# A change to a kernel

A Trainium2 kernel in raw Bass. Each change is traced through the code before it is run; then its result is given, and at the end why.

## The inputs

The reference program's inputs, by name, type and shape:

~~~text
L0_attn_a_x: float32 [4, 1024, 128]
L0_attn_a_w_in: float32 [128, 128]
L0_attn_a_w_x: float32 [128, 96]
L0_attn_a_w_dt: float32 [64, 128]
L0_attn_a_b_dt: float32 [128]
L0_attn_a_A_log: float32 [128, 16]
L0_attn_a_Dp: float32 [128]
L0_attn_b_w_in: float32 [128, 384]
L0_attn_b_b_in: float32 [384]
L0_attn_b_w_conv: float32 [384, 1, 3]
L0_attn_b_b_conv: float32 [384]
L0_attn_b_w1: float32 [3, 64]
L0_attn_b_b1: float32 [64]
L0_attn_b_w2: float32 [64, 64]
L0_attn_b_b2: float32 [64]
L0_attn_b_w3: float32 [64, 128]
L0_attn_b_filt_bias: float32 [128]
L0_attn_b_w_out: float32 [128, 128]
L0_attn_b_b_out: float32 [128]
L0_ffn_Wr: float32 [128, 8]
L0_ffn_br: float32 [8]
L0_ffn_W1: float32 [8, 128, 128]
L0_ffn_b1: float32 [8, 128]
L0_ffn_W2: float32 [8, 128, 128]
L0_ffn_b2: float32 [8, 128]
~~~

## The kernel

This version passes the check below. Parts that the changes do not touch are left out, as marked.

~~~python
from contextlib import ExitStack
import numpy as np
import concourse.bass as bass
from concourse import mybir
F32 = mybir.dt.float32
BF16 = mybir.dt.bfloat16
I32 = mybir.dt.int32
ALU = mybir.AluOpType
ACT = mybir.ActivationFunctionType
AX = mybir.AxisListType.X
P = 128
BATCH, SEQ, D = 4, 1024, 128
TOKENS = BATCH * SEQ
TILES = TOKENS // P
BT = SEQ // P
HALF = SEQ // 2
HT = HALF // P
STATES = 16
RANK = 64
GROUP = P // STATES
GROUPS = D // GROUP
PARTS = 3
QUARTER = 32
QG = QUARTER // GROUP
EXPERTS = 8
# ... lines 26 to 28 left out
DT_MIN, DT_MAX = 0.001, 0.1
EPS = 1e-5
WIDE = D + 1
ZEROED = 16 * (3 * BATCH + 1)
C_ID, C_FLIP, C_TRI = 0, P, 2 * P
C_SEL = 3 * P
C_RED = C_SEL + QG * P
# ... lines 36 to 46 left out
        for part in range(PARTS):
# ... lines 48 to 56 left out
class Plan:
# ... lines 58 to 63 left out
    def sb(self, name, shape, dt=F32):
        return self.memory.enter_context(self.nc.sbuf_tensor(name, shape, dt))
    def dma_sem(self, name):
        return self.ctx.enter_context(self.nc.semaphore(name))
    def sem(self, owner, name):
        s = self.dma_sem(name)
        self.owned[owner].append(s)
        return s
    def sems(self, owner, names):
        return [self.sem(owner, n) for n in names.split()]
    def on(self, engine):
        return self.stages[engine].append
    def run(self):
        with self.nc.Block() as block:
            for name in self.ENGINES:
                def program(eng, name=name):
                    for s in self.owned[name]:
                        eng.sem_inc(s, CREDIT)
# ... lines 82 to 85 left out
def need(eng, sem, count):
    eng.wait_ge(sem, count + CREDIT)
def alone(plan, eng, name):
    eng.sem_inc(plan.passed[name], 1)
def bank(ps, i, n=1):
    return ps[:, i * HALF:(i + n) * HALF]
def build(nc, t):
    with ExitStack() as ctx:
        ps = ctx.enter_context(nc.psum_tensor("ps", [P, 8 * HALF], F32))
        plan = Plan(nc, ctx, ctx)
        m = {"x": plan.sb("x", [P, TOKENS]),
             "const": plan.sb("const", [P, C_END]),
             "tri": plan.sb("tri", [P, P], BF16), "ones": plan.sb("ones", [P, P], BF16),
             "neg_half": plan.sb("neg_half", [P, TILES]),
             "stats": plan.sb("stats", [P, BT, 6]), "moments": plan.sb("moments", [P, BT, 2]),
             "spread": plan.sb("spread", [P, 3, TILES]), "neg_mean": plan.sb("neg_mean", [P, 3, TILES]),
             "rstd": plan.sb("rstd", [P, 3, TILES]), "shift": plan.sb("shift", [P, 3, TILES]),
             "slots": [nc.dram_tensor(f"slots{i}", (2 * TOKENS, WIDE), F32).ap() for i in range(2)],
             "answers": nc.dram_tensor("answers", (2 * TOKENS, D), F32).ap(),
             "steps": nc.dram_tensor("steps", (P, BATCH * PARTS * SEQ), BF16).ap(),
             "taps": nc.dram_tensor("taps", (1, 4 * P), F32).ap()}
# ... lines 107 to 114 stand in the diff
        mixtures_and_conv(plan2, ps, m, t)
        plan2.run()
def project(plan, ps, m, t):
    x, const = m["x"], m["const"]
# ... lines 119 to 125 stand in the diff
    w_in_t = sb("w_in_t", [P, D])
    w_low = sb("w_low", [RANK, D])
    w_z = sb("w_z", [P, D])
    w_b, w_c = sb("w_b", [P, P]), sb("w_c", [P, P])
    stats, moments = sb("in_stats", [P, 2, HT, 6]), sb("in_moments", [P, 2, HT, 2])
# ... lines 131 to 173 stand in the diff
        act.copy(w_low[:, :], ps[0:RANK, HALF:HALF + D])
        act.copy(w_b[:, :], ps[:, 2 * HALF:2 * HALF + P])
# ... lines 176 to 206 stand in the diff
            for i in range(HT):
                dve.bn_aggr(moments[:, q, i, :], stats[:, q, i, :])
            dve.drain()
            dve.tensor_scalar(spread[:, q, :], moments[:, q, :, 1], EPS, None, ALU.add).then_inc(moments_done, 1)
        def normalize(b, q):
            need(dve, rstd_done, b * 2 + (q + 1))
            need(dve, xt_psum, b * 2 + q - 1)
            for i in range(HT):
# ... lines 215 to 241 stand in the diff
        rep = lambda a: a.rearrange("p (n o) -> p n o", o=1).broadcast_to([P, STATES, GROUP])
        pe.matmul(ps[0:RANK, HALF:HALF + D], w_x[:, 0:RANK], w_in_t[:, :], start=True, stop=True)
        pe.matmul(ps[:, 2 * HALF:2 * HALF + P], w_in_t[:, :], rep(w_x[:, RANK:RANK + STATES]), start=True, stop=True)
        pe.matmul(ps[:, 3 * HALF:3 * HALF + P], w_in_t[:, :], rep(w_x[:, RANK + STATES:]), start=True,
                  stop=True).then_inc(fold_psum, 1)
        need(pe, fold_done, 2)
        pe.matmul(ps[:, 4 * HALF:4 * HALF + D], w_low[:, :], w_dt[:, :], start=True, stop=True).then_inc(fold_psum, 1)
        need(pe, fold_done, 3)
        def transpose(b, q):
            need(pe, xn_ready, b * 2 + (q + 1))
            need(pe, xt_ready, b * 2 + q - 1)
            for i in range(HT):
                last = pe.transpose(ps[:, q * HALF + i * P:q * HALF + (i + 1) * P], xn[:, q, i * D:(i + 1) * D], ident)
            last.then_inc(xt_psum, 1)
        def products(b, q):
            need(pe, xt_ready, b * 2 + (q + 1))
            for w, at, full, taken in ((w_z, 2, z_psum, z_taken), (w_in, 3, u_psum, u_taken),
# ... lines 259 to 362 stand in the diff
LAG = 7
LAST_SUM = (GROUPS - 1 + LAG) % GROUPS
def before(u, same):
    j = u - 1
    while not same(j % GROUPS):
        j -= 1
    return j
def upto(u, on_dve):
    mine = [v for v in range(GROUPS) if (v in ON_DVE) == on_dve]
    return (u // GROUPS) * len(mine) + sum(1 for v in mine if v <= u % GROUPS)
def scan(plan, ps, m, t):
    x, const, u_all = m["x"], m["const"], m["u"]
    inp, c_rows, sel, red, stack = m["inp"], m["c_rows"], m["sel"], m["red"], m["stack"]
# ... lines 376 to 383 stand in the diff
    prod_pool = plan.sem("gpsimd", "prod_pool")
    n_dve, n_pool = len(ON_DVE), GROUPS - len(ON_DVE)
    group = lambda u: QG * (u % QUARTERS) + u // QUARTERS
    slot = lambda u: bank(ps, 2 * SLOTS[u], 2)
# ... lines 388 to 396 stand in the diff
            need(pe, scanned, b * GROUPS + before(u, lambda v: SLOTS[v] == SLOTS[u]) + 1)
            g = group(u)
            for q in range(2):
                last = pe.matmul(bank(ps, 2 * SLOTS[u] + q), sel[0:PARTS * QUARTER, (g % QG) * P:(g % QG + 1) * P],
                                 stack[:, g // QG, bass.ds(b * SEQ + q * HALF, HALF)], start=True, stop=True)
            last.then_inc(dt_psum, 1)
        def state_sum(b, r):
            need_products(pe, b, QUARTERS * r + QUARTERS - 1)
            if r == 0:
                need(pe, x_added, b)
            for q in range(2):
                for c in range(QUARTERS):
                    last = pe.matmul(ps[c * QUARTER:(c + 1) * QUARTER, (6 + q) * HALF:(7 + q) * HALF],
                                     red[:, r * QUARTER:(r + 1) * QUARTER],
                                     h[:, (QUARTERS * r + c) * SEQ + q * HALF:(QUARTERS * r + c) * SEQ + (q + 1) * HALF],
                                     start=r == 0, stop=r == QG - 1)
            last.then_inc(summed, 1)
        def back_to_tokens(b):
            need(pe, y_taken, b + 1)
            for i in range(BT):
                last = pe.transpose(ps[:, 6 * HALF + i * P:6 * HALF + (i + 1) * P], y_t[:, i * P:(i + 1) * P], ident)
            last.then_inc(y_psum, 1)
# ... lines 419 to 426 left out
        for b in range(BATCH):
            pe.wait_ge(m["stacked"][b], 16 * PARTS)
# ... lines 429 to 437 left out
    def _(act):
        act.activation(warm[:, :], m["bias_p"][:, 0:1], ACT.Exp)
        with act.Fori(0, BATCH) as b:
            for u in range(GROUPS):
                need(act, dt_psum, b * GROUPS + (u + 1))
                act.activation(slot(u), slot(u), ACT.Exp, scale=m["scale_p"][:, group(u):group(u) + 1],
                               bias=m["bias_p"][:, group(u):group(u) + 1]).then_inc(decay_ready, 1)
    def multiply(eng, done, b, u):
# ... lines 446 to 448 left out
        eng.tensor_tensor(h[:, u * SEQ:(u + 1) * SEQ], h[:, u * SEQ:(u + 1) * SEQ], c_rows[:, bass.ds(b * SEQ, SEQ)],
                          ALU.mult).then_inc(done, 1)
    @plan.on("vector")
    def _(dve):
# ... lines 453 to 457 left out
        def add_to_x(b):
            need(dve, y_psum, b + 1)
            cols = bass.ds(b * SEQ, SEQ)
# ... lines 461 to 481 left out
    def _(pool):
        with pool.Fori(0, BATCH) as b:
            for u in range(GROUPS):
                if u not in ON_DVE:
                    multiply(pool, prod_pool, b, u)
def late_memory(plan, m, t):
    sb = plan.sb
    for name, shape, dt in (
            ("w_r", [P, EXPERTS], F32), ("b_r", [P, EXPERTS], F32), ("b1", [P, EXPERTS], F32), ("b2", [P, EXPERTS * D], F32),
            ("rx", [P, 2, SEQ], F32), ("rx_t", [P, 2, SEQ], F32), ("gated", [P, 2, BT, WIDE], F32), ("back", [P, BATCH, SEQ], F32),
            ("logit", [P, BT, EXPERTS], F32), ("top", [P, BT], F32), ("below", [P, 2, BT, EXPERTS], F32),
            ("prob", [P, 2, BT, EXPERTS], F32), ("ranked", [P, BT, EXPERTS], F32), ("first", [P, 2, BT], F32),
            ("onehot", [P, 2, BT, EXPERTS], BF16), ("own", [P, EXPERTS], F32), ("prior", [P, 2, EXPERTS], BF16),
# ... lines 495 to 502 left out
    def _(sp):
        for dst, src in ((m["w_r"], t["f_Wr"]), (m["b_r"], t["f_br"].rearrange("(o e) -> o e", o=1).broadcast_to([P, EXPERTS])),
                         (m["b1"], t["f_b1_t"]),
                         (m["b2"], t["f_b2"].rearrange("(o e) d -> o (e d)", o=1).broadcast_to([P, EXPERTS * D]))):
            sp.dma_start(dst[:, :], src).then_inc(m["router_in"], 16)
def statistics(dve, m, use, b):
    tiles = bass.ds(b * BT, BT) if not isinstance(b, int) else slice(b * BT, (b + 1) * BT)
    for i in range(BT):
        dve.bn_stats(m["stats"][:, i, :], m["x"][:, bass.ds(b * SEQ + i * D, D)])
    dve.drain()
    for i in range(BT):
        dve.bn_aggr(m["moments"][:, i, :], m["stats"][:, i, :])
    dve.drain()
    dve.tensor_scalar(m["spread"][:, use, tiles], m["moments"][:, :, 1], EPS, None, ALU.add)
    return dve.tensor_scalar(m["neg_mean"][:, use, tiles], m["moments"][:, :, 0], -1.0, None, ALU.mult)
def deviations(pool, m, use, first, rows, chained, count):
    tiles = slice(first * BT, (first + rows) * BT)
    pool.tensor_tensor(m["rstd"][:, use, tiles], m["spread"][:, use, tiles], m["neg_half"][:, 0:rows * BT],
                       ALU.pow).then_inc(chained, 1)
    need(pool, chained, count)
    return pool.tensor_tensor(m["shift"][:, use, tiles], m["neg_mean"][:, use, tiles], m["rstd"][:, use, tiles], ALU.mult)
class Router:
    TRANSPOSED, LOGITS, COUNTS = 0, 6, 7
    def __init__(self, plan, ps, m, tr):
        self.plan, self.ps, self.m, self.tr = plan, ps, m, tr
        self.moments = plan.sem("vector", "r_moments")
        self.rstd = plan.sem("gpsimd", "r_rstd")
# ... lines 530 to 536 left out
    def normalize(self, dve, n):
        m, use = self.m, 0 if n < BATCH else 2
        need(dve, self.rstd, 1 if n < BATCH else n - BATCH + 2)
        need(dve, self.tr.full, self.tr.at("r", n - 2))
        need(dve, self.gated, (n - 1) * BT)
        for i in range(BT):
            tile = n % BATCH * BT + i
            dve.tensor_scalar(m["rx"][:, n % 2, i * D:(i + 1) * D], m["x"][:, tile * D:(tile + 1) * D],
                              m["rstd"][:, use, tile:tile + 1], m["shift"][:, use, tile:tile + 1],
                              ALU.mult, ALU.add).then_inc(self.normal, 1)
    def transpose(self, pe, n):
        self.tr.transpose(pe, "r", n, self.m["rx"][:, n % 2, :], self.normal, n * BT + 1)
    def copy(self, act, n):
        need(act, self.logit_psum, n - 1)
        self.tr.copy(act, "r", n, self.m["rx_t"][:, n % 2, :])
# ... lines 552 to 558 left out
    def choose(self, dve, n):
        m, q = self.m, n % 2
        wide = lambda a: a.rearrange("p (i o) -> p i o", o=1).broadcast_to([P, BT, EXPERTS])
# ... lines 562 to 584 left out
            dve.tensor_tensor(m["prior"][:, 1 - q, :], m["prior"][:, q, :], m["own"][:, :], ALU.add)
    def probabilities(self, act, n):
        need(act, self.below, n + 1)
        need(act, self.placed, n - 1)
        act.activation(self.m["prob"][:, n % 2, :, :], self.m["below"][:, n % 2, :, :], ACT.Exp).then_inc(self.exp, 1)
# ... lines 590 to 600 left out
    def place(self, dve, n):
# ... lines 602 to 605 left out
        dve.drain()
# ... lines 607 to 611 left out
        dve.drain()
        dve.tensor_reduce(m["pos"][:, :], m["cum"][:, :, :], AX, ALU.add)
        dve.drain()
# ... lines 615 to 617 left out
        dve.drain()
# ... lines 619 to 621 left out
        dve.drain()
        dve.scalar_tensor_tensor(out=m["offset"][:, :], in0=m["row"][:, :], scalar=float(EXPERTS * CAP), in1=token,
                                 op0=ALU.add, op1=ALU.subtract)
        dve.drain()
        dve.tensor_tensor(m["offset"][:, :], m["offset"][:, :], m["kept"][:, :], ALU.mult)
        dve.drain()
# ... lines 628 to 630 left out
        dve.tensor_tensor(m["put"][:, q, :], m["offset"][:, :], token, ALU.add).then_inc(self.placed, 1)
    def gate_rows(self, act, n):
        m, q = self.m, n % 2
        need(act, self.gate, n + 1)
        if n >= 2:
            act.wait_ge(*self.scattered(n - 2))
        for i in range(BT):
            act.activation(m["gated"][:, q, i, 0:D], m["rx"][:, q, i * D:(i + 1) * D], ACT.Copy,
                           scale=m["gate"][:, q, i:i + 1]).then_inc(self.gated, 1)
# ... lines 640 to 647 stand in the diff
                                    in_=m["gated"][:, q, i, :], in_offset=None).then_inc(self.put_done[n % BATCH], 16)
class Transposer:
    def __init__(self, plan, ps, m, order):
        self.ps, self.m, self.order = ps, m, order
        self.full, self.left = plan.sem("tensor", "tr_full"), plan.sem("scalar", "tr_left")
    def at(self, who, n):
        return 2 * (self.order.index((who, n)) + 1) if n >= 0 else 0
    def transpose(self, pe, who, n, src, ready, first):
        at = self.at(who, n)
        for i in range(BT):
            if i % HT == 0:
                need(pe, self.left, at - 3 + i // HT)
            need(pe, ready, first + (i if who != "v" else 0))
            last = pe.transpose(self.ps[:, i * P:(i + 1) * P], src[:, i * D:(i + 1) * D], self.m["const"][:, C_ID:C_ID + P])
            if i % HT == HT - 1:
                last.then_inc(self.full, 1)
    def copy(self, act, who, n, dst):
        at = self.at(who, n)
        for h in range(2):
            need(act, self.full, at - 1 + h)
            act.copy(dst[:, h * HALF:(h + 1) * HALF], bank(self.ps, h)).then_inc(self.left, 1)
    def need_copy(self, pe, who, n, h=1):
        need(pe, self.left, self.at(who, n) - 1 + h)
class Experts:
    ROWS, HIDDEN, REPLY = 0, 2, 4
    PAIRS = EXPERTS // 2
    def __init__(self, plan, ps, m, t, router):
        self.plan, self.ps, self.m, self.t, self.router = plan, ps, m, t, router
        self.rows_psum, self.hidden_psum, self.reply_psum = plan.sems("tensor", "e_rows_psum e_hidden_psum e_reply_psum")
        self.rows_t, self.hidden = plan.sems("scalar", "e_rows_t e_hidden")
        self.reply, self.home = plan.sems("vector", "e_reply e_home")
# ... lines 679 to 703 left out
    def tensor(self, pe, layer):
        m, ps, ident = self.m, self.ps, self.m["const"][:, C_ID:C_ID + P]
        with pe.Fori(0, self.PAIRS // 2) as c:
            for k in range(2):
                e = c * 4 + (layer * EXPERTS + 2 * k)
                pe.wait_ge(self.rows_in[k], c * 16 + (layer * (self.PAIRS // 2) + 1) * 16)
                for q in range(2):
                    need(pe, self.rows_t, e + (q - 1))
                    for j in range(HT):
                        last = pe.transpose(ps[:, (self.ROWS + q) * HALF + j * P:(self.ROWS + q) * HALF + (j + 1) * P],
# ... lines 714 to 721 left out
                for q in range(2):
                    need(pe, self.hidden, e + (q + 1))
                    need(pe, self.reply, e + (q - 1))
                    for j in range(HT):
                        last = pe.matmul(ps[:, (self.REPLY + q) * HALF + j * D:(self.REPLY + q) * HALF + (j + 1) * D],
                                         m["hidden"][:, q, j * P:(j + 1) * P], m["e_w2"][:, 2 * k + q, :], start=True, stop=True)
                    last.then_inc(self.reply_psum, 1)
    def scalar(self, act, layer):
        m, ps = self.m, self.ps
        with act.Fori(0, self.PAIRS) as c:
# ... lines 732 to 736 left out
            for q in range(2):
                need(act, self.hidden_psum, e + (q + 1))
                need(act, self.reply_psum, e + (q - 1))
                act.activation(m["hidden"][:, q, :], bank(ps, self.HIDDEN + q), ACT.Relu,
                               bias=m["b1"][:, bass.ds(c * 2 + q, 1)]).then_inc(self.hidden, 1)
    def vector(self, dve, layer):
        m, ps = self.m, self.ps
# ... lines 744 to 768 left out
class Answers:
    def __init__(self, plan, m, experts):
        self.m, self.experts = m, experts
        self.got = [plan.dma_sem(f"got{b}") for b in range(BATCH)]
        self.added = plan.sem("vector", "a_added")
    def fetch(self, sp, layer):
        sp.wait_ge(self.experts.sent, (layer + 1) * self.experts.all_sent)
        for b in range(BATCH):
            need(sp, self.added, (layer - 1) * BATCH + b + 1)
            sp.dma_start(self.m["back"][:, b, :].rearrange("p (i d) -> p i d", d=D),
                         self.m["answers"][TOKENS + b * SEQ:TOKENS + (b + 1) * SEQ, :].rearrange("(i p) d -> p i d", p=P)).then_inc(self.got[b], 16)
    def add(self, dve, layer, b):
        m = self.m
        dve.wait_ge(self.got[b], (layer + 1) * 16)
        for i in range(BT):
            tile = b * BT + i
            last = dve.scalar_tensor_tensor(out=m["x"][:, tile * D:(tile + 1) * D], in0=m["back"][:, b, i * D:(i + 1) * D],
                                            scalar=m["weight"][:, tile:tile + 1], in1=m["x"][:, tile * D:(tile + 1) * D],
                                            op0=ALU.mult, op1=ALU.add)
        last.then_inc(self.added, 1)
class Conv:
    U0, Y, U2, OUT = 2, 2, 4, 4
    PAD = TAPS - 1
    def __init__(self, plan, ps, m, t, tr):
        self.plan, self.ps, self.m, self.t, self.tr = plan, ps, m, t, tr
        sb = plan.sb
# ... lines 795 to 802 left out
        self.u = sb("c_u", [P, 2, 2, self.PAD + SEQ])
        self.s, self.v, self.vt, self.z = sb("c_s", [P, 2, 2, SEQ]), sb("c_v", [P, 2, SEQ]), sb("c_vt", [P, 2, SEQ]), sb("c_z", [P, 2, SEQ])
        self.weights_in, self.taps_out, self.taps_in = plan.dma_sem("c_weights_in"), plan.dma_sem("taps_out"), plan.dma_sem("taps_in")
        self.cleared, self.rstd, self.v_done, self.biased = plan.sems("gpsimd", "c_cleared c_rstd c_v c_biased")
        self.mlp_psum, self.flip_psum, self.u_psum, self.y_psum, self.o_psum = plan.sems(
            "tensor", "c_mlp_psum c_flip_psum c_u_psum c_y_psum c_o_psum")
        self.mlp_exp, self.row_abs, self.toep_done, self.normal, self.u_done, self.s_first = plan.sems(
            "scalar", "c_mlp_exp c_row_abs c_toep c_normal c_u c_s_first")
        self.mlp, self.moments, self.s_done, self.y_read, self.z_done, self.x_done = plan.sems(
            "vector", "c_mlp c_moments c_s c_y_read c_z c_x")
    def load(self, sp):
        t, by_one = self.t, lambda a: a.rearrange("(f o) -> f o", o=1)
        loads = ((self.w_in[:, :, :], t["b_w_in"].rearrange("d (s e) -> d s e", s=3)[:, 0:3:2, :]), (self.b_in[:, :], t["b_b_in_t"]),
                 (self.w_tap[:, :, :], t["b_w_conv"].rearrange("(s e) o j -> e s (o j)", s=3)[:, 0:3:2, :]),
                 (self.b_tap[:, :], t["b_b_conv_t"]), (self.w1[:, :], t["b_w1"]), (self.w2[:, :], t["b_w2"]),
                 (self.w3[:, :], t["b_w3"]), (self.b1[:, :], by_one(t["b_b1"])), (self.b2[:, :], by_one(t["b_b2"])),
                 (self.filt_bias[:, :], by_one(t["b_filt_bias"])),
                 (self.row[:, 0, :], t["b_filt_bias"].rearrange("(o f) -> o f", o=1)),
                 (self.w_out[:, :], t["b_w_out"]), (self.b_out[:, :], t["b_b_out"].rearrange("(o f) -> o f", o=1).broadcast_to([P, D])))
        self.n_weights = 16 * len(loads)
        for dst, src in loads:
# ... lines 824 to 830 stand in the diff
        shifted = bass.AP(tensor=taps.tensor, offset=taps.offset, ap=[[1, P], [1, 2 * P]])
        sp.dma_start(self.flipped[:, :], shifted).then_inc(self.taps_in, 16)
    def clear(self, pool):
        pool.memset(self.time0[:, :], 0.0)
        pool.memset(self.u[:, :, :, 0:self.PAD], 0.0).then_inc(self.cleared, 1)
    def filter_tensor(self, pe):
        at = lambda i: slice((2 + i) * HALF, (2 + i) * HALF + 1)
        pe.wait_ge(self.weights_in, self.n_weights)
# ... lines 839 to 843 left out
        pe.matmul(self.ps[0:1, 4 * HALF:4 * HALF + D], self.col[:, 1, 3:4], self.w3[:, :], start=True, stop=True).then_inc(self.mlp_psum, 1)
# ... lines 845 to 848 left out
    def filter_scalar(self, act):
        act.wait_ge(self.weights_in, self.n_weights)
        act.activation(self.row[:, 1, :], self.row[:, 0, :], ACT.Abs).then_inc(self.row_abs, 1)
        for layer in range(2):
            need(act, self.mlp, 2 * layer + 1)
            act.activation(self.col[:, layer, 1:2], self.col[:, layer, 0:1], ACT.Exp, scale=-1.0).then_inc(self.mlp_exp, 1)
        need(act, self.row_abs, 1)
        act.activation(self.row[:, 1, :], self.row[:, 1, :], ACT.Exp, scale=-0.0).then_inc(self.mlp_exp, 1)
    def toeplitz_scalar(self, act):
        need(act, self.flip_psum, 1)
        act.copy(self.toep[:, :], self.ps[:, 5 * HALF:5 * HALF + 2 * P]).then_inc(self.toep_done, 1)
    def filter_vector(self, dve):
        dve.wait_ge(self.weights_in, self.n_weights)
        for layer, bias in ((0, self.b1), (1, self.b2)):
            c = lambda i: self.col[:, layer, i:i + 1]
            need(dve, self.mlp_psum, layer + 1)
            dve.tensor_tensor(c(0), self.ps[0:FW, (2 + layer) * HALF:(2 + layer) * HALF + 1], bias[:, :], ALU.add).then_inc(self.mlp, 1)
            need(dve, self.mlp_exp, layer + 1)
            dve.tensor_scalar(c(1), c(1), 1.0, None, ALU.add)
            dve.drain()
            dve.reciprocal(c(2), c(1))
            dve.drain()
            dve.tensor_tensor(c(3), c(0), c(2), ALU.mult).then_inc(self.mlp, 1)
        need(dve, self.mlp_exp, 3)
        need(dve, self.mlp_psum, 3)
        dve.tensor_tensor(self.row[:, 2, :], self.ps[0:1, 4 * HALF:4 * HALF + D], self.row[:, 1, :], ALU.mult).then_inc(self.mlp, 1)
    def normalize(self, act, b):
        need(act, self.rstd, b + 1)
        need(act, self.tr.full, self.tr.at("c", b - 2))
        for i in range(BT):
            tile = b * BT + i
            act.activation(self.xn[:, b % 2, i * D:(i + 1) * D], self.m["x"][:, tile * D:(tile + 1) * D], ACT.Identity,
                           scale=self.m["rstd"][:, 1, tile:tile + 1], bias=self.m["shift"][:, 1, tile:tile + 1]).then_inc(self.normal, 1)
    def transpose(self, pe, b):
        self.tr.transpose(pe, "c", b, self.xn[:, b % 2, :], self.normal, b * BT + 1)
    def copy(self, act, b):
        need(act, self.u_psum, 2 * b - 2)
        self.tr.copy(act, "c", b, self.xt[:, b % 2, :])
    def streams(self, pe, b):
        for s, at in enumerate((self.U0, self.U2)):
# ... lines 889 to 892 left out
            for q in range(2):
                self.tr.need_copy(pe, "c", b, q)
                last = pe.matmul(bank(self.ps, at + q), self.w_in[:, s, :], self.xt[:, b % 2, q * HALF:(q + 1) * HALF],
                                 start=True, stop=True)
            last.then_inc(self.u_psum, 1)
    def take_streams(self, act, b):
        q = b % 2
        for s, at in enumerate((self.U0, self.U2)):
            need(act, self.u_psum, 2 * b + s + 1)
            need(act, self.s_done, 2 * b - 2 + s)
            act.activation(self.u[:, q, s, self.PAD:], bank(self.ps, at, 2), ACT.Identity,
                           bias=self.b_in[:, 2 * s:2 * s + 1]).then_inc(self.u_done, 1)
    def first_tap(self, act, b):
        q = b % 2
        for s in range(2):
            need(act, self.u_done, 2 * b + s + 1)
            need(act, self.z_done, b - 1)
            act.activation(self.s[:, q, s, :], self.u[:, q, s, 0:SEQ], ACT.Identity, scale=self.w_tap[:, s, 0:1],
                           bias=self.b_tap[:, 2 * s:2 * s + 1]).then_inc(self.s_first, 1)
    def taps(self, dve, b):
# ... lines 913 to 997 left out
    def _(sp):
        conv.load(sp)
        conv.filter_sync(sp)
        for layer in range(2):
            experts.sync(sp, layer)
            answers.fetch(sp, layer)
        for b in range(BATCH):
            need(sp, answers.added, BATCH + b + 1)
            sp.dma_start(t["out"][b:b + 1, :, :].rearrange("b (i p) d -> p (b i) d", p=P),
                         m["x"][:, b * SEQ:(b + 1) * SEQ].rearrange("p (i d) -> p i d", d=D)).then_inc(out_done, 16)
        sp.wait_ge(out_done, 16 * BATCH)
    @plan.on("tensor")
    def _(pe):
        pe.wait_ge(m["router_in"], 16 * 4)
        row_steps((lambda b: router.transpose(pe, b), 0), (lambda b: router.count(pe, b), 1), (lambda b: router.logits(pe, b), 0))
        conv.filter_tensor(pe)
        conv.toeplitz_tensor(pe)
        experts.tensor(pe, 0)
        row_steps((lambda b: conv.output(pe, b), 2),
                  (lambda b: conv.transpose(pe, b), 0), (lambda b: conv.v_transpose(pe, b), 1),
                  (lambda b: conv.streams(pe, b), 0), (lambda b: router.count(pe, second(b)), 3),
                  (lambda b: conv.long_conv(pe, b), 1),
                  (lambda b: router.transpose(pe, second(b)), 2), (lambda b: router.logits(pe, second(b)), 2))
        experts.tensor(pe, 1)
    @plan.on("scalar")
    def _(act):
        row_steps((lambda b: router.probabilities(act, b), 1),
                  (lambda b: router.copy(act, b), 0), (lambda b: router.gate_rows(act, b), 1))
        conv.filter_scalar(act)
        conv.toeplitz_scalar(act)
        experts.scalar(act, 0)
        row_steps((lambda b: conv.normalize(act, b), 0), (lambda b: conv.copy(act, b), 0), (lambda b: conv.v_copy(act, b), 1),
                  (lambda b: conv.take_streams(act, b), 0), (lambda b: router.probabilities(act, second(b)), 3),
                  (lambda b: conv.first_tap(act, b), 0), (lambda b: router.gate_rows(act, second(b)), 3),
                  (lambda b: router.copy(act, second(b)), 2))
        experts.scalar(act, 1)
# ... lines 1034 to 1095 left out
~~~

## The check

Each version is built for the chip and then run in the instruction-level simulator with its race detector on. The run must end, and the outputs must be finite and agree with the reference within bounds. A version can fail by a data race, a semaphore race, a deadlock, NaN or inf, wrong values, a read of memory that it has not written, or a refusal by the build. The simulator fills memory that was never written with NaN and refuses most reads of bytes that still belong to an earlier tile.

## Change 1, to the kernel above

~~~diff
--- before.py
+++ after.py
@@ -107,8 +107,8 @@
         with ExitStack() as early:
             plan.memory = early
             m["zeroed"] = plan.dma_sem("zeroed")
+            m["skip"], m["skip_in"] = plan.sb("skip", [P, 1]), plan.dma_sem("skip_in")
             project(plan, ps, m, t)
-            step(plan, ps, m, t)
             scan(plan, ps, m, t)
             plan.run()
         plan2 = Plan(nc, ctx, ctx, "2")
@@ -119,7 +119,7 @@
     sb = plan.sb
     ident = const[:, C_ID:C_ID + P]
     m["states"] = states = sb("states", [P, GROUPS * SEQ])
-    m["exp_z"], m["sp"] = exp_z, relu_z = states[:, GROUPS * SEQ - 2 * TOKENS:GROUPS * SEQ - TOKENS], states[:, GROUPS * SEQ - TOKENS:]
+    exp_z, sp_all = states[:, GROUPS * SEQ - 2 * TOKENS:GROUPS * SEQ - TOKENS], states[:, GROUPS * SEQ - TOKENS:]
     m["inp"], m["c_rows"], m["u"] = inp, c_rows, u = sb("inp", [P, TOKENS]), sb("c_rows", [P, TOKENS]), sb("u", [P, TOKENS])
     zero = sb("zero", [P, BT * WIDE])
     w_in, w_x, w_dt, b_dt = sb("w_in", [P, D]), sb("w_x", [P, RANK + 2 * STATES]), sb("w_dt", [RANK, D]), sb("b_dt", [P, 1])
@@ -131,43 +131,86 @@
     spread, rstd = sb("in_spread", [P, 2, HT]), sb("in_rstd", [P, 2, HT])
     m["scratch"] = scratch = sb("scratch", [P, 3 * SEQ])
     xn, xn_t, abs_z = (scratch[:, i * SEQ:(i + 1) * SEQ].rearrange("p (q s) -> p q s", q=2) for i in range(3))
+    a_neg = sb("a_neg", [P, STATES])
+    a_range = sb("a_range", [P, P])
+    a_p = sb("a_p", [P, GROUPS])
+    m["scale_p"], m["bias_p"] = scale_p, bias_p = sb("scale_p", [P, GROUPS]), sb("bias_p", [P, GROUPS])
+    m["sel"], m["red"] = sb("sel", [P, QG * P], BF16), sb("red", [P, QG * QUARTER])
+    part, rest = sb("part", [P, PARTS * SEQ], BF16), sb("rest", [P, SEQ])
+    dtu = sb("dtu", [P, SEQ])
+    m["stack"] = stack = sb("stack", [PARTS * QUARTER, QUARTER // GROUP, TOKENS], BF16)
     x_in = [plan.dma_sem(f"x_in{b}") for b in range(BATCH)]
-    weights_in, consts_in = plan.dma_sem("weights_in"), plan.dma_sem("consts_in")
-    zero_made, half_made, rstd_done = plan.sems("gpsimd", "zero_made half_made rstd_done")
-    tri_made, moments_done, xn_ready, z_taken = plan.sems("vector", "tri_made moments_done xn_ready z_taken")
-    fold_psum, xt_psum, z_psum, u_psum, b_psum, c_psum = plan.sems("tensor", "fold_psum xt_psum z_psum u_psum b_psum c_psum")
-    fold_done, xt_ready, abs_done, u_taken, b_taken, c_taken, exp_done = plan.sems(
-        "scalar", "fold_done xt_ready abs_done u_taken b_taken c_taken exp_done")
-    m["exp_done"] = exp_done
+    weights_in, ident_in, consts_in, a_in = (plan.dma_sem(n) for n in ("weights_in", "ident_in", "consts_in", "a_in"))
+    steps_out = plan.dma_sem("steps_out")
+    m["stacked"] = stacked = [plan.dma_sem(f"stacked{b}") for b in range(BATCH)]
+    zero_made, half_made, rstd_done, rest_done = plan.sems("gpsimd", "zero_made half_made rstd_done rest_done")
+    moments_done, xn_ready, z_taken, a_made, sp_done, dtu_done, lo_done, inp_done = plan.sems(
+        "vector", "moments_done xn_ready z_taken a_made sp_done dtu_done lo_done inp_done")
+    fold_psum, xt_psum, z_psum, u_psum, b_psum, c_psum, q_psum = plan.sems(
+        "tensor", "fold_psum xt_psum z_psum u_psum b_psum c_psum q_psum")
+    fold_done, xt_ready, abs_done, u_taken, b_taken, c_taken, exp_done, a_exp, ln_done, hi_done, mid_done = plan.sems(
+        "scalar", "fold_done xt_ready abs_done u_taken b_taken c_taken exp_done a_exp ln_done hi_done mid_done")
+    parts_free = plan.sem("sync", "parts_free")
     @plan.on("sync")
     def _(sp):
         for b in range(BATCH):
             sp.dma_start(x[:, b * SEQ:(b + 1) * SEQ].rearrange("p (i d) -> p i d", d=D),
                          t["x"][b:b + 1, :, :].rearrange("b (i p) d -> p (b i) d", p=P)).then_inc(x_in[b], 16)
+        sp.dma_start(a_neg[:, :], t["a_A_log"]).then_inc(a_in, 16)
+        sp.dma_start(a_p[:, :], t["a_A_log_p"]).then_inc(a_in, 16)
+        sp.dma_start(m["skip"][:, :], t["a_Dp"].rearrange("(d o) -> d o", o=1)).then_inc(m["skip_in"], 16)
         need(sp, zero_made, 1)
+        def clear(dst, b):
+            wide = dst.shape[1]
+            sp.dma_start(dst[b * SEQ:(b + 1) * SEQ, :].rearrange("(p j) d -> p (j d)", p=P),
+                         zero[:, 0:BT * wide]).then_inc(m["zeroed"], 16)
+        sp.dma_start(m["taps"][:, :], zero[0:1, 0:4 * P]).then_inc(m["zeroed"], 16)
+        for b in range(BATCH):
+            need(sp, lo_done, b + 1)
+            sp.dma_start(m["steps"][:, b * PARTS * SEQ:(b + 1) * PARTS * SEQ], part[:, :]).then_inc(steps_out, 16)
+            sp.wait_ge(steps_out, b * 16 + 16)
+            sp.sem_inc(parts_free, 1)
+            for a in range(PARTS):
+                sp.dma_start(stack[a * QUARTER:(a + 1) * QUARTER, :, b * SEQ:(b + 1) * SEQ],
+                             m["steps"][:, (b * PARTS + a) * SEQ:(b * PARTS + a + 1) * SEQ].rearrange(
+                                 "(q r) s -> r q s", r=QUARTER)).then_inc(stacked[b], 16)
         for dst in m["slots"] + [m["answers"][TOKENS:, :]]:
             for b in range(BATCH):
-                wide = dst.shape[1]
-                sp.dma_start(dst[b * SEQ:(b + 1) * SEQ, :].rearrange("(p j) d -> p (j d)", p=P),
-                             zero[:, 0:BT * wide]).then_inc(m["zeroed"], 16)
-        sp.dma_start(m["taps"][:, :], zero[0:1, 0:4 * P]).then_inc(m["zeroed"], 16)
+                clear(dst, b)
+        sp.wait_ge(m["zeroed"], ZEROED)
     @plan.on("gpsimd")
     def _(pool):
         pool.memset(m["neg_half"][:, :], -0.5).then_inc(half_made, 1)
         pool.memset(m["ones"][:, :], 1.0)
         pool.memset(zero[:, :], 0.0).then_inc(zero_made, 1)
         need(pool, half_made, 1)
-        with pool.Fori(0, BATCH) as b:
+        def remainder(b):
+            need(pool, hi_done, b + 1)
+            need(pool, lo_done, b)
+            alone(plan, pool, "gpsimd")
+            pool.tensor_tensor(rest[:, :], sp_all[:, bass.ds(b * SEQ, SEQ)], part[:, 0:SEQ], ALU.subtract).then_inc(rest_done, 1)
+        def deviation(b):
             for q in range(2):
                 need(pool, moments_done, b * 2 + (q + 1))
                 pool.tensor_tensor(rstd[:, q, :], spread[:, q, :], m["neg_half"][:, 0:HT], ALU.pow).then_inc(rstd_done, 1)
+        deviation(0)
+        deviation(1)
+        with pool.Fori(1, BATCH - 1) as b:
+            for q in range(2):
+                need(pool, moments_done, b * 2 + (q + 3))
+                pool.tensor_tensor(rstd[:, q, :], spread[:, q, :], m["neg_half"][:, 0:HT], ALU.pow).then_inc(rstd_done, 1)
+                if q == 0:
+                    remainder(b - 1)
+        remainder(BATCH - 2)
+        remainder(BATCH - 1)
     @plan.on("scalar")
     def _(act):
-        act.dma_start(const[:, :], t["table"]).then_inc(consts_in, 16)
         act.dma_start(w_in[:, :], t["a_w_in"]).then_inc(weights_in, 16)
+        act.dma_start(const[:, 0:P], t["table"][:, 0:P]).then_inc(ident_in, 16)
         act.dma_start(w_x[:, :], t["a_w_x"]).then_inc(weights_in, 16)
         act.dma_start(w_dt[:, :], t["a_w_dt"]).then_inc(weights_in, 16)
         act.dma_start(b_dt[:, :], t["a_b_dt"].rearrange("(d o) -> d o", o=1)).then_inc(weights_in, 16)
+        act.dma_start(const[:, P:], t["table"][:, P:]).then_inc(consts_in, 16)
         need(act, fold_psum, 1)
         act.copy(w_in_t[:, :], ps[:, 0:D]).then_inc(fold_done, 1)
         need(act, fold_psum, 2)
@@ -176,31 +219,58 @@
         act.copy(w_c[:, :], ps[:, 3 * HALF:3 * HALF + P]).then_inc(fold_done, 1)
         need(act, fold_psum, 3)
         act.copy(w_z[:, :], ps[:, 4 * HALF:4 * HALF + D]).then_inc(fold_done, 1)
-        with act.Fori(0, BATCH) as b:
+        def logarithm(b):
+            need(act, exp_done, b * 2 + 2)
+            cols = bass.ds(b * SEQ, SEQ)
+            act.activation(exp_z[:, cols], exp_z[:, cols], ACT.Ln, bias=1.0).then_inc(ln_done, 1)
+        def first_part(b):
+            need(act, sp_done, b + 1)
+            need(act, parts_free, b)
+            act.copy(part[:, 0:SEQ], sp_all[:, bass.ds(b * SEQ, SEQ)]).then_inc(hi_done, 1)
+        def second_part(b):
+            need(act, rest_done, b + 1)
+            act.copy(part[:, SEQ:2 * SEQ], rest[:, :]).then_inc(mid_done, 1)
+        def tokens(b):
             for q in range(2):
                 need(act, xt_psum, b * 2 + (q + 1))
                 need(act, c_psum, b * 2 + q - 1)
                 act.copy(xn_t[:, q, :], bank(ps, q)).then_inc(xt_ready, 1)
+        def projections(b, q):
+            cols = bass.ds(b * SEQ + q * HALF, HALF)
+            need(act, z_psum, b * 2 + (q + 1))
+            act.activation(abs_z[:, q, :], bank(ps, 2), ACT.Abs, bias=b_dt[:, 0:1]).then_inc(abs_done, 1)
+            need(act, u_psum, b * 2 + (q + 1))
+            act.copy(u[:, cols], bank(ps, 3)).then_inc(u_taken, 1)
+            need(act, b_psum, b * 2 + (q + 1))
+            act.copy(inp[:, cols], bank(ps, 4)).then_inc(b_taken, 1)
+            need(act, c_psum, b * 2 + (q + 1))
+            act.copy(c_rows[:, cols], bank(ps, 5)).then_inc(c_taken, 1)
+        def exponentials(b):
             for q in range(2):
-                cols = bass.ds(b * SEQ + q * HALF, HALF)
-                need(act, z_psum, b * 2 + (q + 1))
-                act.activation(abs_z[:, q, :], bank(ps, 2), ACT.Abs, bias=b_dt[:, 0:1]).then_inc(abs_done, 1)
-                need(act, u_psum, b * 2 + (q + 1))
-                act.copy(u[:, cols], bank(ps, 3)).then_inc(u_taken, 1)
-                need(act, b_psum, b * 2 + (q + 1))
-                act.copy(inp[:, cols], bank(ps, 4)).then_inc(b_taken, 1)
-                need(act, c_psum, b * 2 + (q + 1))
-                act.copy(c_rows[:, cols], bank(ps, 5)).then_inc(c_taken, 1)
                 need(act, abs_done, b * 2 + (q + 1))
-                act.activation(exp_z[:, cols], abs_z[:, q, :], ACT.Exp, scale=-1.0).then_inc(exp_done, 1)
+                act.activation(exp_z[:, bass.ds(b * SEQ + q * HALF, HALF)], abs_z[:, q, :], ACT.Exp,
+                               scale=-1.0).then_inc(exp_done, 1)
+        tokens(0)
+        projections(0, 0)
+        projections(0, 1)
+        exponentials(0)
+        act.wait_ge(a_in, 32)
+        act.activation(a_neg[:, :], a_neg[:, :], ACT.Exp)
+        act.activation(a_p[:, :], a_p[:, :], ACT.Exp).then_inc(a_exp, 1)
+        with act.Fori(1, BATCH) as b:
+            logarithm(b - 1)
+            tokens(b)
+            projections(b, 0)
+            first_part(b - 1)
+            projections(b, 1)
+            second_part(b - 1)
+            exponentials(b)
+        logarithm(BATCH - 1)
+        first_part(BATCH - 1)
+        second_part(BATCH - 1)
     @plan.on("vector")
     def _(dve):
-        dve.wait_ge(consts_in, 16)
-        dve.tensor_copy(m["tri"][:, :], const[:, C_TRI:C_TRI + P])
-        dve.tensor_copy(m["sel"][:, :], const[:, C_SEL:C_SEL + QG * P])
-        dve.tensor_copy(m["red"][:, :], const[:, C_RED:C_RED + QG * QUARTER]).then_inc(tri_made, 1)
-        dve.wait_ge(weights_in, 16 * 4)
-        def statistics(b, q):
+        def statistics_of(b, q):
             for i in range(HT):
                 dve.bn_stats(stats[:, q, i, :], x[:, bass.ds(b * SEQ + (q * HT + i) * D, D)])
             dve.drain()
@@ -215,27 +285,78 @@
                 last = dve.tensor_scalar(xn[:, q, i * D:(i + 1) * D], x[:, bass.ds(b * SEQ + (q * HT + i) * D, D)],
                                          moments[:, q, i, 0:1], rstd[:, q, i:i + 1], ALU.subtract, ALU.mult)
             last.then_inc(xn_ready, 1)
-        for b in range(BATCH):
-            dve.wait_ge(x_in[b], 16)
-            if b == 0:
-                statistics(0, 0)
-                normalize(0, 0)
-                statistics(0, 1)
-                normalize(0, 1)
-        with dve.Fori(0, BATCH - 1) as b:
-            for q in range(2):
-                statistics(b + 1, q)
-                need(dve, abs_done, b * 2 + (q + 1))
-                dve.tensor_scalar(relu_z[:, bass.ds(b * SEQ + q * HALF, HALF)], bank(ps, 2), b_dt[:, 0:1], 0.0,
-                                  ALU.add, ALU.max).then_inc(z_taken, 1)
-                normalize(b + 1, q)
+        def positive(b, q):
+            need(dve, abs_done, b * 2 + (q + 1))
+            dve.tensor_scalar(sp_all[:, bass.ds(b * SEQ + q * HALF, HALF)], bank(ps, 2), b_dt[:, 0:1], 0.0,
+                              ALU.add, ALU.max).then_inc(z_taken, 1)
+        def softplus(b):
+            cols = bass.ds(b * SEQ, SEQ)
+            dve.drain()
+            need(dve, ln_done, b + 1)
+            dve.tensor_tensor(sp_all[:, cols], sp_all[:, cols], exp_z[:, cols], ALU.add).then_inc(sp_done, 1)
+        def step_times_u(b):
+            cols = bass.ds(b * SEQ, SEQ)
+            dve.drain()
+            need(dve, q_psum, b)
+            need(dve, u_taken, b * 2 + 2)
+            dve.scalar_tensor_tensor(out=dtu[:, :], in0=sp_all[:, cols], scalar=DT_MIN / (DT_MAX - DT_MIN), in1=u[:, cols],
+                                     op0=ALU.add, op1=ALU.mult).then_inc(dtu_done, 1)
+        def third_part(b):
+            need(dve, mid_done, b + 1)
+            dve.tensor_tensor(part[:, 2 * SEQ:], rest[:, :], part[:, SEQ:2 * SEQ], ALU.subtract).then_inc(lo_done, 1)
+        def input_rows(b):
+            cols = bass.ds(b * SEQ, SEQ)
+            need(dve, q_psum, b + 1)
+            dve.tensor_tensor(inp[:, cols], inp[:, cols], bank(ps, 6, 2), ALU.mult).then_inc(inp_done, 1)
+        dve.wait_ge(x_in[0], 16)
         for q in range(2):
-            need(dve, abs_done, (BATCH - 1) * 2 + q + 1)
-            dve.tensor_scalar(relu_z[:, (BATCH - 1) * SEQ + q * HALF:(BATCH - 1) * SEQ + (q + 1) * HALF], bank(ps, 2),
-                              b_dt[:, 0:1], 0.0, ALU.add, ALU.max).then_inc(z_taken, 1)
+            statistics_of(0, q)
+        for q in range(2):
+            normalize(0, q)
+        dve.wait_ge(consts_in, 16)
+        dve.tensor_copy(m["tri"][:, :], const[:, C_TRI:C_TRI + P])
+        dve.tensor_copy(m["sel"][:, :], const[:, C_SEL:C_SEL + QG * P])
+        dve.tensor_copy(m["red"][:, :], const[:, C_RED:C_RED + QG * QUARTER])
+        dve.wait_ge(x_in[1], 16)
+        dve.wait_ge(weights_in, 16 * 4)
+        for q in range(2):
+            statistics_of(1, q)
+            positive(0, q)
+            normalize(1, q)
+        need(dve, a_exp, 1)
+        dve.tensor_scalar(a_neg[:, :], a_neg[:, :], -1.0, None, ALU.mult)
+        dve.tensor_scalar(scale_p[:, :], a_p[:, :], -(DT_MAX - DT_MIN), None, ALU.mult)
+        dve.tensor_scalar(bias_p[:, :], a_p[:, :], -DT_MIN, None, ALU.mult)
+        dve.drain()
+        rep = a_neg[:, :].rearrange("p (n o) -> p n o", o=1).broadcast_to([P, STATES, GROUP])
+        dve.tensor_scalar(a_range[:, :].rearrange("p (n j) -> p n j", j=GROUP), rep, DT_MAX - DT_MIN, None,
+                          ALU.mult).then_inc(a_made, 1)
+        dve.wait_ge(x_in[2], 16)
+        dve.wait_ge(x_in[3], 16)
+        with dve.Fori(1, BATCH - 1) as b:
+            statistics_of(b + 1, 0)
+            softplus(b - 1)
+            positive(b, 0)
+            step_times_u(b - 1)
+            normalize(b + 1, 0)
+            statistics_of(b + 1, 1)
+            positive(b, 1)
+            normalize(b + 1, 1)
+            third_part(b - 1)
+            input_rows(b - 1)
+        softplus(BATCH - 2)
+        step_times_u(BATCH - 2)
+        positive(BATCH - 1, 0)
+        positive(BATCH - 1, 1)
+        third_part(BATCH - 2)
+        input_rows(BATCH - 2)
+        softplus(BATCH - 1)
+        step_times_u(BATCH - 1)
+        third_part(BATCH - 1)
+        input_rows(BATCH - 1)
     @plan.on("tensor")
     def _(pe):
-        pe.wait_ge(consts_in, 16)
+        pe.wait_ge(ident_in, 16)
         pe.wait_ge(weights_in, 16 * 4)
         pe.transpose(ps[:, 0:D], w_in[:, :], ident).then_inc(fold_psum, 1)
         need(pe, fold_done, 1)
@@ -259,104 +380,23 @@
                                        (w_b, 4, b_psum, b_taken), (w_c, 5, c_psum, c_taken)):
                 need(pe, taken, b * 2 + q)
                 pe.matmul(bank(ps, at), w[:, :], xn_t[:, q, :], start=True, stop=True).then_inc(full, 1)
-        with pe.Fori(0, BATCH) as b:
+        def step_products(b):
+            need(pe, dtu_done, b + 1)
+            need(pe, inp_done, b)
+            for q in range(2):
+                last = pe.matmul(bank(ps, 6 + q), a_range[:, :], dtu[:, q * HALF:(q + 1) * HALF], start=True, stop=True)
+            last.then_inc(q_psum, 1)
+        for q in range(2):
+            transpose(0, q)
+        for q in range(2):
+            products(0, q)
+        with pe.Fori(1, BATCH) as b:
             for q in range(2):
                 transpose(b, q)
-            for q in range(2):
-                products(b, q)
-def step(plan, ps, m, t):
-    sp_all, exp_z, inp, u = m["sp"], m["exp_z"], m["inp"], m["u"]
-    sb = plan.sb
-    a_neg = sb("a_neg", [P, STATES])
-    a_range, a_min = sb("a_range", [P, P]), sb("a_min", [P, P])
-    a_p = sb("a_p", [P, GROUPS])
-    m["scale_p"], m["bias_p"] = scale_p, bias_p = sb("scale_p", [P, GROUPS]), sb("bias_p", [P, GROUPS])
-    m["sel"], m["red"] = sb("sel", [P, QG * P], BF16), sb("red", [P, QG * QUARTER])
-    part = sb("part", [P, 2, PARTS * SEQ], BF16)
-    rest = m["scratch"][:, 0:2 * SEQ].rearrange("p (q s) -> p q s", q=2)
-    spu = m["scratch"][:, 2 * SEQ:]
-    m["stack"] = stack = sb("stack", [PARTS * QUARTER, QUARTER // GROUP, TOKENS], BF16)
-    a_in, steps_out = plan.dma_sem("a_in"), plan.dma_sem("steps_out")
-    m["stacked"] = stacked = [plan.dma_sem(f"stacked{b}") for b in range(BATCH)]
-    a_exp, ln_done, hi_done, mid_done = plan.sems("scalar", "a_exp ln_done hi_done mid_done")
-    a_made, sp_done, lo_done, inp_done = plan.sems("vector", "a_made sp_done lo_done inp_done")
-    rest_done, spu_done = plan.sems("gpsimd", "rest_done spu_done")
-    q_psum = plan.sem("tensor", "q_psum")
-    parts_free = plan.sem("sync", "parts_free")
-    @plan.on("sync")
-    def _(sp):
-        for b in range(BATCH):
-            need(sp, lo_done, b + 1)
-            sp.dma_start(m["steps"][:, b * PARTS * SEQ:(b + 1) * PARTS * SEQ],
-                         part[:, b % 2, :]).then_inc(steps_out, 16)
-            sp.wait_ge(steps_out, b * 16 + 16)
-            sp.sem_inc(parts_free, 1)
-            for a in range(PARTS):
-                sp.dma_start(stack[a * QUARTER:(a + 1) * QUARTER, :, b * SEQ:(b + 1) * SEQ],
-                             m["steps"][:, (b * PARTS + a) * SEQ:(b * PARTS + a + 1) * SEQ].rearrange(
-                                 "(q r) s -> r q s", r=QUARTER)).then_inc(stacked[b], 16)
-    @plan.on("scalar")
-    def _(act):
-        act.dma_start(a_neg[:, :], t["a_A_log"]).then_inc(a_in, 16)
-        act.dma_start(a_p[:, :], t["a_A_log_p"]).then_inc(a_in, 16)
-        act.wait_ge(a_in, 32)
-        act.activation(a_neg[:, :], a_neg[:, :], ACT.Exp)
-        act.activation(a_p[:, :], a_p[:, :], ACT.Exp).then_inc(a_exp, 1)
-        for b in range(BATCH):
-            cols = slice(b * SEQ, (b + 1) * SEQ)
-            need(act, m["exp_done"], b * 2 + 2)
-            act.activation(exp_z[:, cols], exp_z[:, cols], ACT.Ln, bias=1.0).then_inc(ln_done, 1)
-        with act.Fori(0, BATCH // 2) as bb:
-            for q in range(2):
-                need(act, sp_done, bb * 2 + (q + 1))
-                need(act, parts_free, bb * 2 + q - 1)
-                act.copy(part[:, q, 0:SEQ], sp_all[:, bass.ds((bb * 2 + q) * SEQ, SEQ)]).then_inc(hi_done, 1)
-            for q in range(2):
-                need(act, rest_done, bb * 2 + (q + 1))
-                act.copy(part[:, q, SEQ:2 * SEQ], rest[:, q, :]).then_inc(mid_done, 1)
-    @plan.on("vector")
-    def _(dve):
-        need(dve, a_exp, 1)
-        dve.tensor_scalar(a_neg[:, :], a_neg[:, :], -1.0, None, ALU.mult)
-        dve.tensor_scalar(scale_p[:, :], a_p[:, :], -(DT_MAX - DT_MIN), None, ALU.mult)
-        dve.tensor_scalar(bias_p[:, :], a_p[:, :], -DT_MIN, None, ALU.mult)
-        dve.drain()
-        rep = a_neg[:, :].rearrange("p (n o) -> p n o", o=1).broadcast_to([P, STATES, GROUP])
-        dve.tensor_scalar(a_range[:, :].rearrange("p (n j) -> p n j", j=GROUP), rep, DT_MAX - DT_MIN, None, ALU.mult)
-        dve.tensor_scalar(a_min[:, :].rearrange("p (n j) -> p n j", j=GROUP), rep, DT_MIN, None, ALU.mult).then_inc(a_made, 1)
-        for b in range(BATCH):
-            cols = slice(b * SEQ, (b + 1) * SEQ)
-            need(dve, ln_done, b + 1)
-            dve.tensor_tensor(sp_all[:, cols], sp_all[:, cols], exp_z[:, cols], ALU.add).then_inc(sp_done, 1)
-        with dve.Fori(0, BATCH // 2) as bb:
-            for q in range(2):
-                cols = bass.ds((bb * 2 + q) * SEQ, SEQ)
-                need(dve, mid_done, bb * 2 + (q + 1))
-                dve.tensor_tensor(part[:, q, 2 * SEQ:], rest[:, q, :], part[:, q, SEQ:2 * SEQ], ALU.subtract).then_inc(lo_done, 1)
-                need(dve, q_psum, bb * 2 + (q + 1))
-                dve.tensor_tensor(inp[:, cols], inp[:, cols], bank(ps, 6, 2), ALU.mult).then_inc(inp_done, 1)
-    @plan.on("gpsimd")
-    def _(pool):
-        with pool.Fori(0, BATCH // 2) as bb:
-            for q in range(2):
-                cols = bass.ds((bb * 2 + q) * SEQ, SEQ)
-                need(pool, hi_done, bb * 2 + (q + 1))
-                need(pool, lo_done, bb * 2 + q - 1)
-                alone(plan, pool, "gpsimd")
-                pool.tensor_tensor(rest[:, q, :], sp_all[:, cols], part[:, q, 0:SEQ], ALU.subtract).then_inc(rest_done, 1)
-                need(pool, q_psum, bb * 2 + q)
-                alone(plan, pool, "gpsimd")
-                pool.tensor_tensor(spu[:, :], sp_all[:, cols], u[:, cols], ALU.mult).then_inc(spu_done, 1)
-    @plan.on("tensor")
-    def _(pe):
-        need(pe, a_made, 1)
-        with pe.Fori(0, BATCH) as b:
-            need(pe, spu_done, b + 1)
-            need(pe, inp_done, b)
-            for q in range(2):
-                pe.matmul(bank(ps, 6 + q), a_range[:, :], spu[:, q * HALF:(q + 1) * HALF], start=True, stop=False)
-                last = pe.matmul(bank(ps, 6 + q), a_min[:, :], u[:, bass.ds(b * SEQ + q * HALF, HALF)], start=False, stop=True)
-            last.then_inc(q_psum, 1)
+            products(b, 0)
+            step_products(b - 1)
+            products(b, 1)
+        step_products(BATCH - 1)
 ON_DVE = (2, 5, 8, 11, 14)
 SLOTS = [u % 3 for u in range(GROUPS - 1)] + [1]
 QUARTERS = D // QUARTER
@@ -376,8 +416,8 @@
     ident = const[:, C_ID:C_ID + P]
     h = m["states"]
     y_t = m["scratch"][:, 0:SEQ]
-    skip, warm = plan.sb("skip", [P, 1]), plan.sb("warm", [P, 1])
-    skip_in = plan.dma_sem("skip_in")
+    skip, skip_in = m["skip"], m["skip_in"]
+    warm = plan.sb("warm", [P, 1])
     dt_psum, summed, y_psum = plan.sems("tensor", "dt_psum summed y_psum")
     decay_ready = plan.sem("scalar", "decay_ready")
     scanned, prod_dve, y_taken, x_added = plan.sems("vector", "scanned prod_dve y_taken x_added")
@@ -388,9 +428,6 @@
     def need_products(eng, b, u):
         need(eng, prod_dve, b * n_dve + upto(u, True))
         need(eng, prod_pool, b * n_pool + upto(u, False))
-    @plan.on("sync")
-    def _(sp):
-        sp.dma_start(skip[:, :], t["a_Dp"].rearrange("(d o) -> d o", o=1)).then_inc(skip_in, 16)
     @plan.on("tensor")
     def _(pe):
         def broadcast(b, u):
@@ -640,8 +677,6 @@
     def scatter(self, pool, n):
         m, q = self.m, n % 2
         need(pool, self.placed, n + 1)
-        if n == 0:
-            pool.wait_ge(m["zeroed"], ZEROED)
         for i in range(BT):
             need(pool, self.gated, n * BT + i + 1)
             pool.indirect_dma_start(out=m["slots"][n // BATCH], out_offset=bass.IndirectOffsetOnAxis(m["put"][:, q, i:i + 1], 0),
@@ -824,7 +859,6 @@
             sp.dma_start(dst, src).then_inc(self.weights_in, 16)
     def filter_sync(self, sp):
         taps = self.m["taps"]
-        sp.wait_ge(self.m["zeroed"], ZEROED)
         need(sp, self.mlp, 5)
         sp.dma_start(taps[:, P - 1:2 * P - 1], self.row[:, 2, :]).then_inc(self.taps_out, 16)
         sp.wait_ge(self.taps_out, 16)
~~~

### Trace

1. Hunks in order.
- build: adds `m["skip"]`, `m["skip_in"]`; drops `step`.
- project names: `exp_z`, `sp_all` stay slices of `states`.
- Allocations: `part` becomes one [P, 3*SEQ] BF16 buffer; `rest`, `dtu` get [P, SEQ] each; `a_min` goes. `ident_in` is new and `tri_made` is gone.
- sync: parameter loads, taps clear, steps/stack DMAs, 12 clears, wait on `zeroed`.
- gpsimd: `deviation` and `remainder` interleaved. scalar: `const` split into two loads; batch pipeline one behind.
- vector: softplus, dtu, third part and input rows folded into the loop. tensor: `step_products(b-1)` between `products(b, 0)` and `products(b, 1)`, banks 6 and 7.
- scan: `skip` taken from `m`, its sync block removed. scatter and `filter_sync`: `zeroed` waits removed.

2. Space. Bytes per partition: x 16384, const about 4096, tri and ones 512, neg_half 128, stats/moments 256, four [3, TILES] tensors 1536, states 65536, inp/c_rows/u 49152, zero 4128, weights and folds about 3972, in_* about 320, scratch 12288, a_neg/a_range/a_p/scale/bias 768, sel and red 1536, part 6144, rest and dtu 8192, stack 32768, skip and warm 8. The sum is about 207,700 against about 208 KiB. The old total is 1536 less (-6144 - 512 + 8192). `C_END` is on an unprinted line, taken as C_RED + 128 = 1024 columns. About 5.2 KB remains, so the tensors fit.

3. Does the pipeline deadlock before the loops? DVE runs statistics (0,0), (0,1), then `normalize(0, 0)` with `rstd_done` 1 from `deviation(0)`. PE transposes both halves, ACT copies them, and PE does `products(0, 0)`. ACT `projections(0, 0)` gives abs_done 1. DVE, after `x_in[1]` and weights, runs `statistics_of(1, 0)` and `positive(0, 0)`, giving z_taken 1, which `products(0, 1)` needs. `normalize(1, q)` needs rstd_done 3 and 4 from `deviation(1)` and xt_psum 1 and 2. ACT then does `exponentials(0)` and waits on a_in 32; sync issued both DMAs before `need(sp, zero_made, 1)`. a_exp frees DVE. No cycle here.

4. Trip b = 1. ACT: `logarithm(0)` (exp_done 2), `tokens(1)` (xt_psum 3, 4; xn_ready 3, 4 already given), `projections(1, 0)`. DVE: `statistics_of(2, 0)`, `softplus(0)` (ln_done 1), `positive(1, 0)` (abs_done 3, from ACT before it reaches `first_part(0)`), `step_times_u(0)` (q_psum 0, u_taken 2).
PE: `products(1, 0)` needs z_taken 2, held; `step_products(0)` needs dtu_done 1, inp_done 0; `products(1, 1)` needs z_taken 3.
Pool: moments_done 5, then `remainder(0)` needs hi_done 1, before the q = 1 deviation that `normalize(2, 1)` needs. Could that close a loop? `first_part(0)` needs sp_done 1 and has `logarithm(0)`, `tokens(1)` and `projections(1, 0)` ahead of it on ACT, none of which needs `normalize(2, 1)`. It runs, then rest_done 1, `second_part(0)`, mid_done 1, `third_part(0)`; `positive(1, 1)` gets abs_done 4 once `products(1, 1)` has run. The loop stays open.

5. Trip b = 2 and the tail. `first_part(1)` needs parts_free 1, given by sync after lo_done 1 and steps_out 16. `step_products(1)` needs inp_done 1, from `input_rows(0)` at the end of DVE trip 1. ACT's third trip: `projections(3, 1)` needs z_psum 8, behind `step_products(2)`, needing dtu_done 3 and inp_done 2; DVE runs `step_times_u(2)` before `positive(3, 0)`, and `input_rows(1)` earlier still. z_taken 7 comes from `positive(3, 0)`. `third_part(2)` needs rest_done 3 from `remainder(BATCH - 2)`. Then ln_done 4, dtu_done 4, q_psum 4, parts_free 3: each supplied by an earlier instruction. Every chain ends.

6. Single `part` and `rest`. May ACT overwrite `part[:, 0:SEQ]` for b+1 while Pool or the DMA still reads it? `need(act, parts_free, b)` follows `sp.wait_ge(steps_out, b * 16 + 16)`, itself behind lo_done, mid_done and rest_done. `rest` is rewritten behind `need(pool, lo_done, b)`, and `third_part` waited on mid_done, so both readers are finished. The DVE write of the third part inherits parts_free through hi_done. Closed.

7. PE no longer waits on a_made but reads `a_range`. dtu_done 1 comes from DVE after the `dve.drain()` in `step_times_u`, later in program order than the `a_range` write; drain waits for the engine to go idle. That line orders it. The same drains cover `positive` to `softplus` to `step_times_u` on `sp_all`, where the Trainium skill warns that same-engine read-after-write is unsafe on VectorE.

8. `dtu` reuse: `need(dve, q_psum, b)` holds until both matmuls of b-1 are done. `inp` in `input_rows(b)`: ACT wrote it before `exponentials(b)` and `logarithm(b)`; ACT is strict FIFO, and DVE holds ln_done b+1. Banks 6 and 7 are rewritten behind inp_done b. Bank 2: DVE reads only after abs_done, PE rewrites only after z_taken. The value (sp + DT_MIN/range)*u times a_range equals the removed two-matmul sum.

9. Statistics buffers: spread[q], rstd[q], moments[q] for b+1 are written after `normalize(b, q)` on DVE, which had waited on rstd_done for b. xn is rewritten behind `xt_psum` b*2+q-1, xn_t behind c_psum, abs_z by ACT after its own Exp, whose exp_done `logarithm(b - 1)` waits for.

10. Moved loads. PE in project uses only `ident`, covered by ident_in. DVE waits consts_in before tri/sel/red. weights_in still has four DMAs for 64. `skip` is loaded early; the wait on `skip_in` in scan is on an unprinted line, but the local name is still bound. `warm` reads bias_p after ACT has waited for sp_done, later on DVE than bias_p.

11. Scan entry. Do the first broadcasts meet unread banks 0 to 5? PE is past `step_products(3)`, hence dtu_done 4, hence after `positive(3, 1)` and ln_done 4. `state_sum` on banks 6 and 7 needs prod_dve, later on DVE than `input_rows(3)`. `states` overwritten by h: DVE waited mid_done 4, which covers ACT's and Pool's reads of sp_all.

12. Removed `zeroed` waits. Count: taps 1 + slots 8 + answers 4 = 13, times 16 = 208 = ZEROED. Sync waits for it inside the first plan's program, before plan2's block. The end-of-block code is unprinted, but plan2 reuses the early memory on every engine, so it must order them. `filter_sync` is on sync itself.

13. New operand forms: `Fori(1, BATCH - 1)` with `(b - 1) * SEQ` offsets runs from 0 upward, in bounds; bank operands stay off Pool. `alone` is used as before. Register pressure on DVE cannot be judged from the page.

14. Weighing: no fault found. The riskiest access is the single `part` buffer, closed by `need(act, parts_free, b)`; next is the dropped `zeroed` wait, closed by `sp.wait_ge(m["zeroed"], ZEROED)` in the first plan. The forecast is a pass, with residual doubt about unprinted plan-end code and builder limits.

Verdict before the run: it passes the check (chance of passing: 82 in 100).

### Result

The version passed the check.

## Why change 1 passed

A near version failed with a data race:

~~~text
RaceCondition: Single-core race (core 0)
WRITE(c_u) without proper synchronization with prior op READ(zero) that updates zeroed to 144, but this WRITE only waited on zeroed >= 0. The prior op is SDMA packets on HWDGE queue of SP (qSPDynamicHW) engines 0,1,2,3,4,5,6,7,8,9,10,11,12,13,14,15 (#31 on engine 0).
Prior Instruction I-97 :  SP DMACopy out=[dt.float32@slots1_set+396288:[[1032, 128], [1, 1032]]] in=[dt.float32@zero_set:[[1032, 128], [1, 1032]]] queue=qSPDynamicHW mode=Copy oob_is_err=True cce_op=AluOpType.bypass single_packet=False ant_dge_precooked=True  update:S[zeroed]+=16
[cut]
~~~

From that version to this one:

~~~diff
--- before.py
+++ after.py
@@ -178,4 +178,5 @@
             for b in range(BATCH):
                 clear(dst, b)
+        sp.wait_ge(m["zeroed"], ZEROED)
     @plan.on("gpsimd")
     def _(pool):
@@ -677,6 +678,4 @@
         m, q = self.m, n % 2
         need(pool, self.placed, n + 1)
-        if n == 0:
-            pool.wait_ge(m["zeroed"], ZEROED)
         for i in range(BT):
             need(pool, self.gated, n * BT + i + 1)
@@ -861,5 +860,4 @@
     def filter_sync(self, sp):
         taps = self.m["taps"]
-        sp.wait_ge(self.m["zeroed"], ZEROED)
         need(sp, self.mlp, 5)
         sp.dma_start(taps[:, P - 1:2 * P - 1], self.row[:, 2, :]).then_inc(self.taps_out, 16)
~~~

The weak place is the new position of the 12 clears. They now follow the steps and stack DMAs on sync, so they are the last DMAs of the first plan, and they read the early tensor `zero`. The near version waited for `zeroed` only in the second plan, in `scatter` and `filter_sync`.

Its message shows the result: `WRITE(c_u)` against `READ(zero)`. Late memory lies over the early bytes, and the write "only waited on zeroed >= 0". The value 144 is the ninth of 13 increments: taps, four clears of the first slots tensor, four of the second. Offset 396288 = 3 * 1024 * 129 is the last of the four blocks of that tensor that are cleared. The writer is not named; likely it is `pool.memset(self.u[:, :, :, 0:self.PAD], 0.0)`.

The present version places `sp.wait_ge(m["zeroed"], ZEROED)` at the end of sync's program, 208 = 16 * 13, so every read of `zero` has landed before the first plan ends. The rule comes from the message and code: the source of a DMA on sync's queue stays in use until its completion is waited for, or the full count of a later DMA on the same queue that covers it, and only then may another engine reuse its bytes.

The earlier passing kernel had the same late waits. Likely its protection was that the clears were issued ahead of the steps DMAs, whose full count sync awaited on the same queue; no run isolates this.

On a chip. No chip run of this version is shown, and a pass in the simulator leaves that open.

The trace in hindsight. The forecast was right. Step 12 decided it, with the correct count of 208 and the line that closes the case, and step 14 ranked it second. Step 12 did not name `zero` as the tensor whose bytes `c_u` takes over, so the risk was treated mainly as removed waits. Step 14 put the single `part` buffer first; step 6 closes that correctly.

The recount of step 2 gives 207,724 bytes with `C_END` taken as 1024, leaving about 5,100.

Steps 2, 10, 12 and 13 rested on left-out lines: `C_END`, the wait on `skip_in`, the end of the plan, and registers. The result settles for the checker that the tensors fit, that the builder accepts the loops, and that the plan's end orders the engines.

To carry over. When DMAs that read a scoped SBUF tensor move to the end of a phase, check that their full completion count is awaited before that phase ends, since a wait in the next phase may come after another engine has reused the bytes.
